# A change to a kernel

A Trainium2 kernel in Tile for eight cores. Each change is traced through the code before it is run; then its result is given, and at the end why.

## The inputs

From the reference program:

~~~python
kernel_name = 'mk_macaron_d1_jaxref_r4_a2a419'
~~~

The reference program's inputs, by name, type and shape, before any split over the cores:

~~~text
L0_attn_x: bfloat16 [4, 2048, 256]
L0_attn_Wq: bfloat16 [256, 256]
L0_attn_bq: bfloat16 [256]
L0_attn_Wk: bfloat16 [256, 256]
L0_attn_bk: bfloat16 [256]
L0_attn_Wv: bfloat16 [256, 256]
L0_attn_bv: bfloat16 [256]
L0_attn_Wo: bfloat16 [256, 256]
L0_attn_bo: bfloat16 [256]
L0_ffn_router_w: bfloat16 [256, 8]
L0_ffn_w1: bfloat16 [256, 1024]
L0_ffn_b1: bfloat16 [1024]
L0_ffn_w2: bfloat16 [1024, 256]
L0_ffn_b2: bfloat16 [256]
~~~

## The kernel

This version passes the check below. Lines that stand in the diff are not repeated here, as marked.

~~~python
import numpy as np
import ml_dtypes
import concourse.bass as bass
import concourse.tile as tile
from concourse import mybir
from concourse.libnrt import PhysicalAddress, logical_to_physical_core_id
from concourse.kernels.custom_comms.operand import get_peer_info
ACT = mybir.ActivationFunctionType
ALU = mybir.AluOpType
AX = mybir.AxisListType
F32 = mybir.dt.float32
BF = mybir.dt.bfloat16
ET = mybir.EngineType
P = 128
D = 256
NH = 16
NT = 8
CT = 4
CW = CT * P
NF = 8
SCALE = 0.25
EPS = 1e-5
GC0 = 0.7978845608028654
GC1 = 0.044715
def input_shard_spec():
    return {"L0_attn_x": (("core_a", "core_b"), "hbm", None)}
def _constants():
    half = 8
    inv = 1.0 / 10000.0 ** (np.arange(half, dtype=np.float32) / half)
    ang = np.outer(np.arange(2048, dtype=np.float32), inv)
    ang = np.concatenate([ang, ang], axis=-1)
    cs = np.concatenate([np.cos(ang), np.sin(ang)], axis=-1).astype(np.float32)
    table = np.zeros((8, 32, 1024), np.float32)
    for r in range(8):
        own = cs[(r % 2) * 1024 : (r % 2 + 1) * 1024]
        own = own.reshape(P, NT, 32).transpose(2, 1, 0).reshape(32, 1024)
        table[r] = own
    ident = np.eye(P, dtype=np.float32).astype(ml_dtypes.bfloat16)
# ... lines 39 to 45 stand in the diff
    for j in range(4):
        for d in range(16):
            sel[32 * j + d, 16 * j + d] = 1.0
        sel[32 * j + 16, 64 + j] = 1.0
    return table.reshape(256, 1024), ident, fold, sel
def _route(arm, dst_rank):
    rank = arm.logical % 8
    base = arm.logical - rank
    phys = logical_to_physical_core_id(base + dst_rank, arm.pa.node_id)
    info = get_peer_info(arm.pa, PhysicalAddress.from_phys(phys, node_id=arm.pa.node_id))
    return info.peer_pid, info.peer_routing_id, info.peer_dma_mask
def kernel(tc, ins, outs):
    nc = tc.nc
    table_np, ident_np, fold_np, sel_np = _constants()
    d_table = nc.inline_tensor(table_np, name="rope_table")
    d_ident = nc.inline_tensor(ident_np, name="ident_bf")
    d_fold = nc.inline_tensor(fold_np, name="fold_bf")
    d_sel = nc.inline_tensor(sel_np, name="sel_f32")
    pid = nc.sync.partition_id()
    x_in = ins["L0_attn_x"][0].rearrange("(p n) d -> p n d", n=NT)
    out_view = outs[0].rearrange("b (h p n) d -> (b h) p n d", h=2, n=NT)
    import contextlib
# ... lines 68 to 96 stand in the diff
        wraw = {}
        for k in ["Wk", "Wq", "Wv", "Wo"]:
# ... lines 99 to 209 stand in the diff
                for i in range(2):
                    for o in range(2):
                        nc.tensor.transpose(ps[:, i, o * P : (o + 1) * P], wraw[k][:, o, i * P : (i + 1) * P], ident[:])
# ... lines 213 to 257 stand in the diff
                    cc.remote_dma(kT[2 + c][:], kT[c][:], remote_sem=recv, pid=peer_pid, routing_id=rid, dma_engine_mask=mask)
# ... lines 259 to 339 stand in the diff
~~~

## The check

Each version is built for the chip and then run in the instruction-level simulator with its race detector on. The run must end, and the outputs must be finite and agree with the reference within bounds. A version can fail by a data race, a semaphore race, a deadlock, NaN or inf, wrong values, a read of memory that it has not written, or a refusal by the build. The simulator fills memory that was never written with NaN and refuses most reads of bytes that still belong to an earlier tile. Tile gives a tile its slot at its first write; tiles of one tag take their slots in the order in which the code first writes them, while other ready work may be reordered; a deadlock over slots is found when the kernel is built.

## Change 1, to the kernel above

~~~diff
--- before.py
+++ after.py
@@ -39,7 +39,7 @@
     fold = np.zeros((P, P), np.float32)
     for p in range(P):
         for m in range(P):
-            if p // 32 == m // 32 and m % 32 < 16 and (p % 32) % 16 == m % 32:
+            if p // 32 == m // 32 and p % 16 == m % 16:
                 fold[p, m] = 1.0
     fold = fold.astype(ml_dtypes.bfloat16)
     sel = np.zeros((P, 68), np.float32)
@@ -68,29 +68,36 @@
     with contextlib.ExitStack() as es:
         cp = es.enter_context(tc.sbuf_pool(name="const", bufs=1))
         wp = es.enter_context(tc.sbuf_pool(name="work", bufs=2))
-        ptp = es.enter_context(tc.sbuf_pool(name="pt", bufs=4))
-        ps_s = es.enter_context(tc.psum_pool(name="ps_s", bufs=2))
-        ps_a = es.enter_context(tc.psum_pool(name="ps_a", bufs=2))
-        ps_m = es.enter_context(tc.psum_pool(name="ps_m", bufs=2))
+        ptp = es.enter_context(tc.sbuf_pool(name="pt", bufs=6))
+        ps_s = es.enter_context(tc.psum_pool(name="ps_s", bufs=3))
+        ps_a = es.enter_context(tc.psum_pool(name="ps_a", bufs=1))
+        ps_m = es.enter_context(tc.psum_pool(name="ps_m", bufs=1))
         def ctile(shape, dt, name):
             return cp.tile(shape, dt, name=name, tag=name)
         def pmisc(shape, dt, name):
             return ps_m.tile(shape, dt, name=name, tag="misc")
-        xs = []
-        for c in range(2):
-            xt = ctile([P, CT, D], BF, f"x{c}")
-            nc.sync.dma_start(out=xt[:], in_=x_in[:, c * CT : (c + 1) * CT, :])
-            xs.append(xt)
+        def pbig(shape, dt, name):
+            return ps_s.tile(shape, dt, name=name, tag="s")
+        xp = [ctile([P, CT, D], BF, f"x{c}") for c in range(2)]
+        nc.sync.dma_start(out=xp[0][:], in_=x_in[:, 0:CT, :])
         ident = ctile([P, P], BF, "ident")
         nc.scalar.dma_start(out=ident[:], in_=d_ident[:, :])
         w1 = ctile([P, 2, 1024], BF, "w1")
         nc.scalar.dma_start(out=w1[:], in_=ins["L0_ffn_w1"].rearrange("(c p) f -> p c f", p=P))
-        w2 = ctile([P, NF, D], BF, "w2")
-        nc.scalar.dma_start(out=w2[:], in_=ins["L0_ffn_w2"].rearrange("(c p) f -> p c f", p=P))
         rw = ctile([P, 2, 8], BF, "rw")
         nc.sync.dma_start(out=rw[:], in_=ins["L0_ffn_router_w"].rearrange("(c p) f -> p c f", p=P))
         b1r = ctile([NF, P], BF, "b1r")
         nc.sync.dma_start(out=b1r[:], in_=ins["L0_ffn_b1"][:].rearrange("(t p) -> t p", p=P))
+        w2 = ctile([P, NF, D], BF, "w2")
+        nc.scalar.dma_start(out=w2[:], in_=ins["L0_ffn_w2"].rearrange("(c p) f -> p c f", p=P))
+        nc.sync.dma_start(out=xp[1][:], in_=x_in[:, CT:, :])
+        rope = ctile([P, 1024], F32, "rope")
+        for j in range(4):
+            nc.sync.dma_start(out=rope[32 * j : 32 * j + 32, :], in_=d_table[bass.ds(pid * 32, 32), :])
+        fold = ctile([P, P], BF, "fold")
+        nc.sync.dma_start(out=fold[:], in_=d_fold[:, :])
+        sel = ctile([P, 68], F32, "sel")
+        nc.sync.dma_start(out=sel[:], in_=d_sel[:, :])
         rows = ctile([1, 5, D], BF, "rows")
         for i, k in enumerate(["L0_ffn_b2", "L0_attn_bq", "L0_attn_bk", "L0_attn_bv", "L0_attn_bo"]):
             nc.gpsimd.dma_start(out=rows[0:1, i, :], in_=ins[k][:].unsqueeze(0))
@@ -99,111 +106,148 @@
             t = ctile([P, 2, D], BF, f"raw{k}")
             nc.gpsimd.dma_start(out=t[:], in_=ins[f"L0_attn_{k}"].rearrange("(c p) f -> p c f", p=P))
             wraw[k] = t
-        rope = ctile([P, 1024], F32, "rope")
-        for j in range(4):
-            nc.sync.dma_start(out=rope[32 * j : 32 * j + 32, :], in_=d_table[bass.ds(pid * 32, 32), :])
-        fold = ctile([P, P], BF, "fold")
-        nc.sync.dma_start(out=fold[:], in_=d_fold[:, :])
-        sel = ctile([P, 68], F32, "sel")
-        nc.sync.dma_start(out=sel[:], in_=d_sel[:, :])
         ones = ctile([1, CW], BF, "ones")
         nc.vector.memset(ones[:], 1.0)
         nhalf = ctile([P, CT], F32, "nhalf")
         nc.gpsimd.memset(nhalf[:], -0.5)
-        va = []
-        for c in range(4):
-            t = ctile([P, CT, NH, 32], BF, f"va{c}")
-            va.append(t)
+        warm = ctile([P, CW], BF, "warm")
+        nc.vector.memset(warm[:], 0.0)
+        va = [ctile([P, CT, NH, 32], BF, f"va{c}") for c in range(4)]
         for c in range(2):
             nc.gpsimd.memset(va[c][:, :, :, 16:32], 1.0)
         kT = [ctile([P, 4, CW], BF, f"kT{c}") for c in range(4)]
         qT = [ctile([P, 4, CW], BF, f"qT{c}") for c in range(2)]
-        b1ps = pmisc([P, NF], BF, "b1ps")
-        nc.tensor.transpose(b1ps[:], b1r[:], ident[:NF, :NF])
         b1 = ctile([P, NF], F32, "b1")
-        nc.vector.tensor_copy(b1[:], b1ps[:])
-        def layernorm(src, dst, tag):
+        wT = {}
+        bqk = {k: ctile([P, 4], F32, f"P{k}") for k in ("bq", "bk")}
+        bvb = ctile([P, D], F32, "bvb")
+        x1 = [ctile([P, CT, D], F32, f"x1_{c}") for c in range(2)]
+        x2 = ctile([P, NT, D], F32, "x2")
+        part = [ctile([P, CW], F32, f"part{g}") for g in range(4)]
+        recs = ctile([P, 4, NT, 4], F32, "recs")
+        def layernorm(src, dst, n, tag):
             st = wp.tile([P, CT, 6], F32, name=f"st{tag}", tag="st")
             mv = wp.tile([P, CT, 2], F32, name=f"mv{tag}", tag="mv")
             rs = wp.tile([P, CT], F32, name=f"rs{tag}", tag="rs")
-            for t in range(CT):
+            for t in range(n):
                 nc.vector.bn_stats(st[:, t, :], src[:, t, :])
                 nc.vector.bn_aggr(mv[:, t, :], st[:, t, :])
-            nc.gpsimd.tensor_scalar(rs[:], mv[:, :, 1], EPS, None, op0=ALU.add)
-            nc.gpsimd.tensor_tensor(rs[:], rs[:], nhalf[:], op=ALU.pow)
-            for t in range(CT):
+            nc.gpsimd.tensor_scalar(rs[:, :n], mv[:, :n, 1], EPS, None, op0=ALU.add)
+            nc.gpsimd.tensor_tensor(rs[:, :n], rs[:, :n], nhalf[:, :n], op=ALU.pow)
+            for t in range(n):
                 nc.vector.tensor_scalar(
                     dst[:, t, :], src[:, t, :], mv[:, t, 0:1], rs[:, t : t + 1],
                     op0=ALU.subtract, op1=ALU.mult,
                 )
-        def transposed(src, tag):
-            dst = wp.tile([P, 2, CW], BF, name=f"tT{tag}", tag="tT")
-            ps = pmisc([P, 2, CW], BF, f"tp{tag}")
+        def transposed(src, n, tag, split=False):
+            w = n * P
+            dst = wp.tile([P, 2, w], BF, name=f"tT{tag}", tag=f"tT{n}")
+            ps = pmisc([P, 2, w], BF, f"tp{tag}")
             for c in range(2):
-                for t in range(CT):
+                for t in range(n):
                     nc.tensor.transpose(ps[:, c, t * P : (t + 1) * P], src[:, t, c * P : (c + 1) * P], ident[:])
-            nc.vector.tensor_copy(dst[:], ps[:])
+                if split and c == 1:
+                    nc.scalar.copy(dst[:, c, :], ps[:, c, :])
+                elif split:
+                    nc.vector.tensor_copy(dst[:, c, :], ps[:, c, :])
+            if not split:
+                nc.vector.tensor_copy(dst[:], ps[:])
             return dst
-        def router(xnT, tag):
-            lp = pmisc([P, CT, 8], F32, f"lp{tag}")
-            for t in range(CT):
+        def router_mm(xnT, n, tag, lp):
+            for t in range(n):
                 for c in range(2):
                     nc.tensor.matmul(lp[:, t, :], lhsT=xnT[:, c, t * P : (t + 1) * P], rhs=rw[:, c, :],
                                      start=(c == 0), stop=(c == 1))
             m = wp.tile([P, CT, 1], F32, name=f"rm{tag}", tag="rm")
             l = wp.tile([P, CT, 8], F32, name=f"rl{tag}", tag="rl")
+            nc.vector.tensor_reduce(m[:, :n], lp[:, :n], axis=AX.X, op=ALU.max)
+            nc.vector.tensor_tensor(l[:, :n], lp[:, :n], m[:, :n].to_broadcast([P, n, 8]), op=ALU.subtract)
+            return l
+        def router_exp(l, n, tag):
             e = wp.tile([P, CT, 8], F32, name=f"re{tag}", tag="re")
+            nc.scalar.activation(e[:, :n], l[:, :n], ACT.Exp)
+            return e
+        def router_w(e, n, tag):
             z = wp.tile([P, CT, 1], F32, name=f"rz{tag}", tag="rz")
             top = wp.tile([P, CT, 8], F32, name=f"rt{tag}", tag="rt")
             w = wp.tile([P, CT, 1], F32, name=f"rw{tag}", tag="rwt", bufs=4)
-            nc.vector.tensor_reduce(m[:], lp[:], axis=AX.X, op=ALU.max)
-            nc.vector.tensor_tensor(l[:], lp[:], m[:].to_broadcast([P, CT, 8]), op=ALU.subtract)
-            nc.scalar.activation(e[:], l[:], ACT.Exp)
-            nc.vector.tensor_reduce(z[:], e[:], axis=AX.X, op=ALU.add)
-            nc.vector.reciprocal(z[:], z[:])
-            nc.vector.tensor_tensor(e[:], e[:], z[:].to_broadcast([P, CT, 8]), op=ALU.mult)
-            for t in range(CT):
+            nc.vector.tensor_reduce(z[:, :n], e[:, :n], axis=AX.X, op=ALU.add)
+            nc.vector.reciprocal(z[:, :n], z[:, :n])
+            nc.vector.tensor_tensor(e[:, :n], e[:, :n], z[:, :n].to_broadcast([P, n, 8]), op=ALU.mult)
+            for t in range(n):
                 nc.vector.max(top[:, t, :], e[:, t, :])
-            nc.vector.tensor_tensor(z[:], top[:, :, 0:1], top[:, :, 1:2], op=ALU.add)
-            nc.vector.reciprocal(z[:], z[:])
-            nc.vector.tensor_tensor(top[:, :, 0:2], top[:, :, 0:2], z[:].to_broadcast([P, CT, 2]), op=ALU.mult)
-            nc.vector.scalar_tensor_tensor(w[:], top[:, :, 0:1], 0.0, top[:, :, 1:2], op0=ALU.add, op1=ALU.add)
-            nc.vector.tensor_scalar(w[:], w[:], 0.5, None, op0=ALU.mult)
+            nc.vector.tensor_tensor(z[:, :n], top[:, :n, 0:1], top[:, :n, 1:2], op=ALU.add)
+            nc.vector.reciprocal(z[:, :n], z[:, :n])
+            nc.vector.tensor_tensor(top[:, :n, 0:2], top[:, :n, 0:2], z[:, :n].to_broadcast([P, n, 2]), op=ALU.mult)
+            nc.vector.scalar_tensor_tensor(w[:, :n], top[:, :n, 0:1], 0.0, top[:, :n, 1:2], op0=ALU.add, op1=ALU.add)
+            nc.vector.tensor_scalar(w[:, :n], w[:, :n], 0.5, None, op0=ALU.mult)
             return w
-        def ffn(src, dst, tag, direct):
-            xn = wp.tile([P, CT, D], BF, name=f"xn{tag}", tag="xn")
-            layernorm(src, xn, tag)
-            xnT = transposed(xn, tag)
-            hT = wp.tile([P, NF, CW], BF, name=f"hT{tag}", tag="hT")
+        def ffn2_mm(ps, hT, t):
             for f in range(NF):
-                ps = pmisc([P, CW], F32, f"hp{tag}{f}")
-                for c in range(2):
-                    nc.tensor.matmul(ps[:], lhsT=w1[:, c, f * P : (f + 1) * P], rhs=xnT[:, c, :],
-                                     start=(c == 0), stop=(c == 1))
-                if direct:
-                    nc.scalar.activation(hT[:, f, :], ps[:], ACT.Gelu_apprx_tanh, bias=b1[:, f : f + 1])
-                else:
-                    u = wp.tile([P, CW], BF, name=f"gu{tag}{f}", tag="gu")
-                    v = wp.tile([P, CW], BF, name=f"gv{tag}{f}", tag="gv")
-                    th = wp.tile([P, CW], BF, name=f"gt{tag}{f}", tag="gt")
-                    nc.vector.tensor_scalar(u[:], ps[:], b1[:, f : f + 1], None, op0=ALU.add)
-                    nc.vector.tensor_tensor(v[:], u[:], u[:], op=ALU.mult)
-                    nc.vector.tensor_scalar(v[:], v[:], GC1, 1.0, op0=ALU.mult, op1=ALU.add)
-                    nc.vector.tensor_tensor(v[:], v[:], u[:], op=ALU.mult)
-                    nc.scalar.activation(th[:], v[:], ACT.Tanh, scale=GC0)
-                    nc.vector.tensor_scalar(th[:], th[:], 1.0, 0.5, op0=ALU.add, op1=ALU.mult)
-                    nc.vector.tensor_tensor(hT[:, f, :], th[:], u[:], op=ALU.mult)
-            w = router(xnT, tag)
-            for t in range(CT):
-                ps = pmisc([P, D], F32, f"fp{tag}{t}")
-                for f in range(NF):
-                    nc.tensor.matmul(ps[:], lhsT=hT[:, f, t * P : (t + 1) * P], rhs=w2[:, f, :],
-                                     start=(f == 0), stop=False)
-                nc.tensor.matmul(ps[:], lhsT=ones[:, :P], rhs=rows[0:1, 0, :], start=False, stop=True)
-                nc.vector.scalar_tensor_tensor(dst[:, t, :], ps[:], w[:, t, :], src[:, t, :],
-                                               op0=ALU.mult, op1=ALU.add)
-        x1 = [ctile([P, CT, D], F32, f"x1_{c}") for c in range(2)]
-        wT = {}
+                nc.tensor.matmul(ps, lhsT=hT[:, f, t * P : (t + 1) * P], rhs=w2[:, f, :], start=(f == 0), stop=False)
+                if f % 2 == 1:
+                    yield 1
+            nc.tensor.matmul(ps, lhsT=ones[:, :P], rhs=rows[0:1, 0, :], start=False, stop=True)
+        def run(gen):
+            for _ in gen:
+                pass
+        def hidden_direct(xnT, n, tag):
+            w = n * P
+            hT = wp.tile([P, NF, w], BF, name=f"hT{tag}", tag=f"hT{n}", bufs=2 if n == 4 else 1)
+            k = 512 // w
+            for f0 in range(0, NF, 2 * k):
+                ps = pbig([P, 2, k, w], F32, f"hp{tag}{f0}")
+                for a in range(2):
+                    for b in range(k):
+                        f = f0 + a * k + b
+                        for c in range(2):
+                            nc.tensor.matmul(ps[:, a, b, :], lhsT=w1[:, c, f * P : (f + 1) * P], rhs=xnT[:, c, :],
+                                             start=(c == 0), stop=(c == 1))
+                for a in range(2):
+                    for b in range(k):
+                        f = f0 + a * k + b
+                        nc.scalar.activation(hT[:, f, :], ps[:, a, b, :], ACT.Gelu_apprx_tanh, bias=b1[:, f : f + 1])
+            return hT
+        def hidden_tanh(xnT, n, tag, out):
+            w = n * P
+            hT = wp.tile([P, NF, w], BF, name=f"hT{tag}", tag=f"hT{n}", bufs=2 if n == 4 else 1)
+            u = wp.tile([P, NF, w], BF, name=f"gu{tag}", tag=f"gu{n}", bufs=1)
+            k = 512 // w
+            s = 2 * k
+            th = {}
+            def tanh_part(f0):
+                v = wp.tile([P, s, w], BF, name=f"gv{tag}{f0}", tag="gv")
+                uu = u[:, f0 : f0 + s, :]
+                nc.vector.tensor_tensor(v[:], uu, uu, op=ALU.mult)
+                nc.vector.tensor_scalar(v[:], v[:], GC1, 1.0, op0=ALU.mult, op1=ALU.add)
+                nc.vector.tensor_tensor(v[:], v[:], uu, op=ALU.mult)
+                th[f0] = v
+            def finish_part(f0):
+                t = wp.tile([P, s, w], BF, name=f"gt{tag}{f0}", tag="gt")
+                nc.scalar.activation(t[:], th[f0][:], ACT.Tanh, scale=GC0)
+                nc.vector.tensor_scalar(t[:], t[:], 1.0, 0.5, op0=ALU.add, op1=ALU.mult)
+                nc.vector.tensor_tensor(hT[:, f0 : f0 + s, :], t[:], u[:, f0 : f0 + s, :], op=ALU.mult)
+            pend = None
+            for f0 in range(0, NF, k):
+                ps = pmisc([P, k, w], F32, f"hp{tag}{f0}")
+                for b in range(k):
+                    f = f0 + b
+                    for c in range(2):
+                        nc.tensor.matmul(ps[:, b, :], lhsT=w1[:, c, f * P : (f + 1) * P], rhs=xnT[:, c, :],
+                                         start=(c == 0), stop=(c == 1))
+                nc.vector.tensor_tensor(u[:, f0 : f0 + k, :], ps[:],
+                                        b1[:, f0 : f0 + k].unsqueeze(2).to_broadcast([P, k, w]), op=ALU.add)
+                if pend is not None and f0 % s == 0:
+                    finish_part(pend)
+                    pend = None
+                if f0 % s == s - k:
+                    pend = f0 + k - s
+                    tanh_part(pend)
+                yield 99
+            yield 99
+            finish_part(pend)
+            yield 99
+            out.append(hT)
         def prep_weights():
             for k in ["Wk", "Wq", "Wv", "Wo"]:
                 ps = pmisc([P, 2, D], BF, f"wps{k}")
@@ -213,45 +257,64 @@
                 if k in ("Wk", "Wq"):
                     t = ctile([P, 2, NH, 32], BF, f"T{k}")
                     v = ps[:].rearrange("p c (h d) -> p c h d", d=16)
-                    nc.vector.tensor_copy(t[:, :, :, 0:16], v)
-                    nc.vector.tensor_scalar(t[:, :, :, 16:24], v[:, :, :, 8:16], -1.0, None, op0=ALU.mult)
-                    nc.vector.tensor_copy(t[:, :, :, 24:32], v[:, :, :, 0:8])
+                    nc.scalar.copy(t[:, :, :, 0:16], v)
+                    nc.scalar.activation(t[:, :, :, 16:24], v[:, :, :, 8:16], ACT.Copy, scale=-1.0)
+                    nc.scalar.copy(t[:, :, :, 24:32], v[:, :, :, 0:8])
                 else:
                     t = ctile([P, 2, D], BF, f"T{k}")
-                    nc.vector.tensor_copy(t[:], ps[:])
+                    nc.scalar.copy(t[:], ps[:])
                 wT[k] = t
+        def prep_bias():
+            ps = pmisc([P, 8], F32, "bps")
             for i, k in ((1, "bq"), (2, "bk")):
                 t = ctile([1, NH, 32], BF, f"T{k}")
                 v = rows[0:1, i, :].rearrange("p (h d) -> p h d", d=16)
-                nc.vector.tensor_copy(t[:, :, 0:16], v)
-                nc.vector.tensor_scalar(t[:, :, 16:24], v[:, :, 8:16], -1.0, None, op0=ALU.mult)
-                nc.vector.tensor_copy(t[:, :, 24:32], v[:, :, 0:8])
-                wT[k] = t
-        def project(c):
-            xn = wp.tile([P, CT, D], BF, name=f"an{c}", tag="xn")
-            layernorm(x1[c], xn, f"a{c}")
-            xnT = transposed(xn, f"a{c}")
-            for dst, wk, bk in ((kT[c], "Wk", "bk"), (qT[c], "Wq", "bq")):
+                nc.gpsimd.tensor_copy(t[:, :, 0:16], v)
+                nc.gpsimd.tensor_scalar(t[:, :, 16:24], v[:, :, 8:16], -1.0, None, op0=ALU.mult)
+                nc.gpsimd.tensor_copy(t[:, :, 24:32], v[:, :, 0:8])
                 for g in range(4):
-                    ps = pmisc([P, CW], F32, f"pj{wk}{c}{g}")
+                    nc.tensor.matmul(ps[:, 4 * (i - 1) + g : 4 * (i - 1) + g + 1], lhsT=t[0:1, 4 * g : 4 * g + 4, :],
+                                     rhs=ones[0:1, 0:1], start=True, stop=True)
+            nc.scalar.copy(bqk["bq"][:], ps[:, 0:4])
+            nc.scalar.copy(bqk["bk"][:], ps[:, 4:8])
+            ps = pmisc([P, D], F32, "bvps")
+            nc.tensor.matmul(ps[:], lhsT=ones[0:1, :P], rhs=rows[0:1, 3, :], start=True, stop=True)
+            nc.scalar.copy(bvb[:], ps[:])
+        def k_group(c, g, xnT, pool):
+            ps = pool([P, CW], F32, f"pk{c}{g}")
+            for i in range(2):
+                nc.tensor.matmul(ps[:], lhsT=wT["Wk"][:, i, 4 * g : 4 * g + 4, :], rhs=xnT[:, i, :],
+                                 start=(i == 0), stop=(i == 1))
+            nc.vector.scalar_tensor_tensor(kT[c][:, g, :], ps[:], bqk["bk"][:, g : g + 1],
+                                           rope[:, c * CW : (c + 1) * CW], op0=ALU.add, op1=ALU.mult)
+            yield 2
+        def q_group(c, g, xnT, pool):
+            ps = pool([P, CW], F32, f"pq{c}{g}")
+            for i in range(2):
+                nc.tensor.matmul(ps[:], lhsT=wT["Wq"][:, i, 4 * g : 4 * g + 4, :], rhs=xnT[:, i, :],
+                                 start=(i == 0), stop=(i == 1))
+            r = wp.tile([P, CW], BF, name=f"rp{c}{g}", tag="rp")
+            nc.vector.scalar_tensor_tensor(r[:], ps[:], bqk["bq"][:, g : g + 1],
+                                           rope[:, c * CW : (c + 1) * CW], op0=ALU.add, op1=ALU.mult)
+            yield 99
+            ps = pool([P, CW], F32, f"pf{c}{g}")
+            nc.tensor.matmul(ps[:], lhsT=fold[:], rhs=r[:], start=True, stop=True)
+            nc.vector.tensor_copy(qT[c][:, g, :], ps[:])
+            yield 1
+        def v_proj(c, xnT, pool):
+            for t0 in range(0, CT, 2):
+                ps = pool([P, 2, D], F32, f"pv{c}{t0}")
+                for b in range(2):
+                    t = t0 + b
                     for i in range(2):
-                        nc.tensor.matmul(ps[:], lhsT=wT[wk][:, i, 4 * g : 4 * g + 4, :], rhs=xnT[:, i, :],
-                                         start=(i == 0), stop=False)
-                    nc.tensor.matmul(ps[:], lhsT=wT[bk][0:1, 4 * g : 4 * g + 4, :], rhs=ones[:], start=False, stop=True)
-                    r = wp.tile([P, CW], BF, name=f"rp{wk}{c}{g}", tag="rp")
-                    nc.vector.tensor_tensor(r[:], ps[:], rope[:, c * CW : (c + 1) * CW], op=ALU.mult)
-                    ps2 = pmisc([P, CW], F32, f"pf{wk}{c}{g}")
-                    nc.tensor.matmul(ps2[:], lhsT=fold[:], rhs=r[:], start=True, stop=True)
-                    nc.vector.tensor_copy(dst[:, g, :], ps2[:])
-            for t in range(CT):
-                ps = pmisc([P, D], F32, f"pv{c}{t}")
-                for i in range(2):
-                    nc.tensor.matmul(ps[:], lhsT=xnT[:, i, t * P : (t + 1) * P], rhs=wT["Wv"][:, i, :],
-                                     start=(i == 0), stop=False)
-                nc.tensor.matmul(ps[:], lhsT=ones[:, :P], rhs=rows[0:1, 3, :], start=False, stop=True)
-                nc.vector.tensor_copy(va[c][:, t, :, 0:16], ps[:].rearrange("p (h d) -> p h d", d=16))
+                        nc.tensor.matmul(ps[:, b, :], lhsT=xnT[:, i, t * P : (t + 1) * P], rhs=wT["Wv"][:, i, :],
+                                         start=(i == 0), stop=(i == 1))
+                    nc.vector.tensor_tensor(va[c][:, t, :, 0:16], ps[:, b, :].rearrange("p (h d) -> p h d", d=16),
+                                            bvb[:].rearrange("p (h d) -> p h d", d=16), op=ALU.add)
+                yield 2
         def exchange(c):
-            with tc.collective(replica_groups=[list(range(8))], shared_outs=[kT[2 + c][:], va[2 + c][:]], sems=1, alternate_barrier_sems=True) as cc:
+            with tc.collective(replica_groups=[list(range(8))], shared_outs=[kT[2 + c][:], va[2 + c][:]], sems=1,
+                               alternate_barrier_sems=True) as cc:
                 (recv,) = cc.sems
                 for arm in tc.SwitchCoreId([ET.Pool], n=128):
                     peer_pid, rid, mask = _route(arm, (arm.logical % 8) ^ 1)
@@ -259,81 +322,239 @@
                     cc.remote_dma(va[2 + c][:], va[c][:], remote_sem=recv, pid=peer_pid, routing_id=rid, dma_engine_mask=mask)
                     n = 2 * bin(mask).count("1")
                     cc.wait_inc(recv, n, acquire=[kT[2 + c][:], va[2 + c][:]])
-        def attend(qb, g, kts, acc, name):
-            for i, kt in enumerate(kts):
-                kc, kk = divmod(kt, CT)
-                for jp in range(2):
-                    s = ps_s.tile([P, 2, CW], F32, name=f"s{name}_{i}_{jp}", tag="s")
-                    for jj in range(2):
-                        j = 2 * jp + jj
-                        nc.tensor.matmul(s[:, jj, :], lhsT=kT[kc][32 * j : 32 * j + 32, g, kk * P : (kk + 1) * P],
-                                         rhs=qT[qb][32 * j : 32 * j + 32, g, :], start=True, stop=True,
-                                         tile_position=(32 * j, 0))
-                    pt = ptp.tile([P, 2, CW], BF, name=f"p{name}_{i}_{jp}", tag="pt")
-                    nc.scalar.activation(pt[:], s[:], ACT.Exp, scale=SCALE)
-                    for jj in range(2):
-                        j = 2 * jp + jj
-                        nc.tensor.matmul(acc[32 * j : 32 * j + 32, :], lhsT=va[kc][:, kk, 4 * g + j, :],
-                                         rhs=pt[:, jj, :], start=(i == 0), stop=(i == len(kts) - 1),
-                                         tile_position=(0, 32 * j))
-        def normalize(fin, ctx, g, name):
-            ps = pmisc([P, CT, 68], F32, f"nz{name}")
-            for t in range(CT):
-                nc.tensor.matmul(ps[:, t, :], lhsT=fin[:, t * P : (t + 1) * P], rhs=sel[:], start=True, stop=True)
-            rec = wp.tile([P, CT, 4, 1], F32, name=f"rec{name}", tag="rec")
-            nc.vector.reciprocal(rec[:], ps[:, :, 64:68].unsqueeze(3))
-            nc.vector.tensor_tensor(
-                ctx[:, :, g * 64 : (g + 1) * 64].rearrange("p t (j d) -> p t j d", d=16),
-                ps[:, :, 0:64].rearrange("p t (j d) -> p t j d", d=16),
-                rec[:].to_broadcast([P, CT, 4, 16]), op=ALU.mult)
-        x2 = [ctile([P, CT, D], F32, f"x2_{c}") for c in range(2)]
-        yb = [ctile([P, CT, D], BF, f"y_{c}") for c in range(2)]
-        rbuf = [ctile([P, 7, CT, D], BF, f"rbuf{c}") for c in range(2)]
-        def out_proj(c, ctx):
-            cT = transposed(ctx, f"c{c}")
-            for t in range(CT):
-                ps = pmisc([P, D], F32, f"po{c}{t}")
-                for i in range(2):
-                    nc.tensor.matmul(ps[:], lhsT=cT[:, i, t * P : (t + 1) * P], rhs=wT["Wo"][:, i, :],
-                                     start=(i == 0), stop=False)
-                nc.tensor.matmul(ps[:], lhsT=ones[:, :P], rhs=rows[0:1, 4, :], start=False, stop=True)
-                nc.vector.tensor_tensor(x2[c][:, t, :], ps[:], x1[c][:, t, :], op=ALU.add)
-        def gather(c):
-            with tc.collective(replica_groups=[list(range(8))], shared_outs=[rbuf[c][:]], sems=1, alternate_barrier_sems=True) as cc:
+        def gather(y, rbuf, t0, n):
+            with tc.collective(replica_groups=[list(range(8))], shared_outs=[rbuf[:]], sems=1,
+                               alternate_barrier_sems=True) as cc:
                 (recv,) = cc.sems
                 for arm in tc.SwitchCoreId([ET.Pool, ET.SP], n=128):
                     rank = arm.logical % 8
                     if rank == 0:
                         total = 0
-                        phys0 = logical_to_physical_core_id(arm.logical, arm.pa.node_id)
                         for r in range(1, 8):
                             src = PhysicalAddress.from_phys(
                                 logical_to_physical_core_id(arm.logical + r, arm.pa.node_id), node_id=arm.pa.node_id)
                             total += bin(get_peer_info(src, arm.pa).peer_dma_mask).count("1")
                         cc.wait_entry_barrier(synchronizes=[])
-                        cc.wait_inc(recv, total, acquire=[rbuf[c][:]])
-                        nc.sync.dma_start(out=out_view[0][:, c * CT : (c + 1) * CT, :], in_=yb[c][:])
+                        cc.wait_inc(recv, total, acquire=[rbuf[:]])
+                        nc.sync.dma_start(out=out_view[0][:, t0 : t0 + n, :], in_=y[:])
                         for r in range(1, 8):
-                            nc.sync.dma_start(out=out_view[r][:, c * CT : (c + 1) * CT, :], in_=rbuf[c][:, r - 1])
+                            nc.sync.dma_start(out=out_view[r][:, t0 : t0 + n, :], in_=rbuf[:, r - 1])
                     else:
                         peer_pid, rid, mask = _route(arm, 0)
-                        cc.remote_dma(rbuf[c][:, rank - 1], yb[c][:], remote_sem=recv, pid=peer_pid, routing_id=rid,
+                        cc.remote_dma(rbuf[:, rank - 1], y[:], remote_sem=recv, pid=peer_pid, routing_id=rid,
                                       dma_engine_mask=mask)
-        ffn(xs[0], x1[0], "f0", True)
-        prep_weights()
-        project(0)
-        exchange(0)
-        ffn(xs[1], x1[1], "f1", True)
-        project(1)
-        exchange(1)
-        for qb in range(2):
-            ctx = wp.tile([P, CT, D], BF, name=f"ctx{qb}", tag="ctx")
+        def mk_batches():
+            out = []
+            def seg(name, q0, n, kts, partial):
+                m = 512 // n
+                for g in range(4):
+                    for i in range(0, len(kts), m):
+                        out.append(dict(seg=name, q0=q0, n=n, g=g, kts=kts[i : i + m], first=i == 0,
+                                        last=i + m >= len(kts), partial=partial))
+            seg(0, 0, 512, list(range(0, 4)), 0)
+            seg(1, 0, 512, list(range(8, 12)), 1)
+            seg(2, 0, 512, list(range(4, 8)) + list(range(12, 16)), 2)
+            seg(3, 512, 256, list(range(16)), None)
+            seg(4, 768, 128, list(range(16)), None)
+            seg(5, 896, 128, list(range(16)), None)
+            for k, b in enumerate(out):
+                b["id"] = k
+            return out
+        batches = mk_batches()
+        acc_now = [None]
+        def emit_qk(b):
+            n, g = b["n"], b["g"]
+            tiles = [pbig([P, 2, CW], F32, f"s{b['id']}_{x}") for x in range(2)]
+            for m, kt in enumerate(b["kts"]):
+                kc, kk = divmod(kt, CT)
+                for j in range(4):
+                    nc.tensor.matmul(tiles[j // 2][:, j % 2, m * n : (m + 1) * n],
+                                     lhsT=kT[kc][32 * j : 32 * j + 32, g, kk * P : (kk + 1) * P],
+                                     rhs=qT[b["q0"] // CW][32 * j : 32 * j + 32, g, b["q0"] % CW : b["q0"] % CW + n],
+                                     start=True, stop=True, tile_position=(32 * j, 0))
+            b["s"] = tiles
+        def emit_exp(b):
+            b["p"] = []
+            for x in range(2):
+                pt = ptp.tile([P, 2, CW], BF, name=f"p{b['id']}_{x}", tag="pt")
+                nc.scalar.activation(pt[:], b["s"][x][:], ACT.Exp, scale=SCALE)
+                b["p"].append(pt)
+        def emit_pv(b):
+            n, g = b["n"], b["g"]
+            if b["first"]:
+                acc_now[0] = ps_a.tile([P, CW], F32, name=f"acc{b['id']}", tag="acc")
+            acc = acc_now[0]
+            for m, kt in enumerate(b["kts"]):
+                kc, kk = divmod(kt, CT)
+                for j in range(4):
+                    nc.tensor.matmul(acc[32 * j : 32 * j + 32, :n], lhsT=va[kc][:, kk, 4 * g + j, :],
+                                     rhs=b["p"][j // 2][:, j % 2, m * n : (m + 1) * n],
+                                     start=(b["first"] and m == 0), stop=(b["last"] and m == len(b["kts"]) - 1),
+                                     tile_position=(0, 32 * j))
+            if not b["last"]:
+                return None
+            with tc.high_priority():
+                if b["partial"] == 0:
+                    nc.vector.tensor_copy(part[g][:], acc[:])
+                    return None
+                if b["partial"] == 1:
+                    nc.vector.tensor_tensor(part[g][:], acc[:], part[g][:], op=ALU.add)
+                    return None
+                fin = wp.tile([P, CW], F32, name=f"fin{b['id']}", tag="fin", bufs=4)
+                if b["partial"] == 2:
+                    nc.vector.tensor_tensor(fin[:], acc[:], part[g][:], op=ALU.add)
+                else:
+                    nc.vector.tensor_copy(fin[:, :n], acc[:, :n])
+                return fin
+        ctx_of = {}
+        def norm_gen(fin, t0, n, g, name):
+            if g == 0:
+                ctx_of[t0] = wp.tile([P, n, D], BF, name=f"ctx{name}", tag=f"ctx{n}", bufs=1)
+            ctx = ctx_of[t0]
+            yield 99
+            ps = pmisc([P, n, 68], F32, f"nz{name}{g}")
+            for t in range(n):
+                nc.tensor.matmul(ps[:, t, :], lhsT=fin[:, t * P : (t + 1) * P], rhs=sel[:], start=True, stop=True)
+            rec = recs[:, g, t0 : t0 + n, :]
+            nc.vector.reciprocal(rec, ps[:, :, 64:68])
+            nc.vector.tensor_tensor(
+                ctx[:, :, g * 64 : (g + 1) * 64].rearrange("p t (j d) -> p t j d", d=16),
+                ps[:, :, 0:64].rearrange("p t (j d) -> p t j d", d=16),
+                rec.unsqueeze(3).to_broadcast([P, n, 4, 16]), op=ALU.mult)
+            yield 99
+        def finish_gen(t0, n, direct, rbuf):
+            tag = f"q{t0}"
+            ctx = ctx_of[t0]
+            cT = transposed(ctx, n, f"c{tag}")
+            yield 99
+            for a in range(0, n, 2):
+                k = min(2, n - a)
+                ps = pmisc([P, k, D], F32, f"po{tag}{a}")
+                for b in range(k):
+                    t = a + b
+                    for i in range(2):
+                        nc.tensor.matmul(ps[:, b, :], lhsT=cT[:, i, t * P : (t + 1) * P], rhs=wT["Wo"][:, i, :],
+                                         start=(i == 0), stop=False)
+                    nc.tensor.matmul(ps[:, b, :], lhsT=ones[:, :P], rhs=rows[0:1, 4, :], start=False, stop=True)
+                T = t0 + a
+                nc.vector.tensor_tensor(x2[:, T : T + k, :], ps[:], x1[T // CT][:, T % CT : T % CT + k, :], op=ALU.add)
+                yield 99
+            src = x2[:, t0 : t0 + n, :]
+            xn = wp.tile([P, n, D], BF, name=f"xn{tag}", tag=f"xn{n}", bufs=2 if n == 4 else 1)
+            layernorm(src, xn, n, tag)
+            yield 99
+            yield 99
+            if n > 2:
+                yield 99
+            xnT = transposed(xn, n, tag)
+            yield 99
+            lp = pmisc([P, CT, 8], F32, f"lp{tag}")
+            l = router_mm(xnT, n, tag, lp)
+            yield 99
+            e = router_exp(l, n, tag)
+            w = router_w(e, n, tag)
+            if direct:
+                hT = hidden_direct(xnT, n, tag)
+            else:
+                o = []
+                yield from hidden_tanh(xnT, n, tag, o)
+                hT = o[0]
+            y = wp.tile([P, n, D], BF, name=f"y{tag}", tag=f"y{tag}", bufs=1)
+            for t in range(n):
+                ps = pmisc([P, D], F32, f"fp{tag}{t}")
+                yield from ffn2_mm(ps[:], hT, t)
+                nc.vector.scalar_tensor_tensor(y[:, t, :], ps[:], w[:, t, :], x2[:, t0 + t, :],
+                                               op0=ALU.mult, op1=ALU.add)
+                yield 99
+            gather(y, rbuf, t0, n)
+        def start_gen(an):
+            for g in (1, 2, 3):
+                yield from k_group(0, g, an, pmisc)
+                if g == 1:
+                    yield from q_group(0, 1, an, pmisc)
+            exchange(0)
+            yield from q_group(0, 2, an, pmisc)
+            yield from q_group(0, 3, an, pmisc)
+        def chunk1_gen(hT, w):
+            for t0 in range(0, CT, 2):
+                ps = pmisc([P, 2, D], F32, f"fpB{t0}")
+                for b in range(2):
+                    yield from ffn2_mm(ps[:, b, :], hT, t0 + b)
+                for b in range(2):
+                    nc.vector.scalar_tensor_tensor(x1[1][:, t0 + b, :], ps[:, b, :], w[:, t0 + b, :], xp[1][:, t0 + b, :],
+                                                   op0=ALU.mult, op1=ALU.add)
+                yield 99
+            xn = wp.tile([P, CT, D], BF, name="anB", tag="xn4")
+            layernorm(x1[1], xn, CT, "aB")
+            yield 99
+            yield 99
+            yield 99
+            an = transposed(xn, CT, "aB")
+            yield 99
             for g in range(4):
-                acc = ps_a.tile([P, CW], F32, name=f"acc{qb}{g}", tag="acc")
-                attend(qb, g, list(range(16)), acc, f"{qb}{g}")
-                fin = wp.tile([P, CW], F32, name=f"fin{qb}{g}", tag="fin")
-                nc.vector.tensor_copy(fin[:], acc[:])
-                normalize(fin, ctx, g, f"{qb}{g}")
-            out_proj(qb, ctx)
-            ffn(x2[qb], yb[qb], f"g{qb}", qb == 1)
-            gather(qb)
+                yield from k_group(1, g, an, pmisc)
+            yield from v_proj(1, an, pmisc)
+            exchange(1)
+            for g in range(4):
+                yield from q_group(1, g, an, pmisc)
+        rbufs = {t0: ctile([P, 7, n, D], BF, f"rbuf{t0}") for t0, n in ((0, 4), (4, 2), (6, 1), (7, 1))}
+        with tc.manual_schedule(engines={ET.PE, ET.Activation}):
+            wps = pbig([P, 2, CW], F32, "warmps")
+            for i in range(8):
+                nc.tensor.matmul(wps[:, i % 2, :], lhsT=warm[:, :P], rhs=warm[:], start=True, stop=True)
+            b1ps = pmisc([P, NF], BF, "b1ps")
+            nc.tensor.transpose(b1ps[:], b1r[:], ident[:NF, :NF])
+            nc.vector.tensor_copy(b1[:], b1ps[:])
+            xn = wp.tile([P, CT, D], BF, name="xnA", tag="xn4")
+            layernorm(xp[0], xn, CT, "A")
+            xnT = transposed(xn, CT, "A", split=True)
+            lp = pmisc([P, CT, 8], F32, "lpA")
+            l = router_mm(xnT, CT, "A", lp)
+            hA = hidden_direct(xnT, CT, "A")
+            xnB = wp.tile([P, CT, D], BF, name="xnB", tag="xn4")
+            layernorm(xp[1], xnB, CT, "B")
+            e = router_exp(l, CT, "A")
+            w = router_w(e, CT, "A")
+            ps = pbig([P, CT, D], F32, "fpA")
+            for t in range(CT):
+                run(ffn2_mm(ps[:, t, :], hA, t))
+                nc.vector.scalar_tensor_tensor(x1[0][:, t, :], ps[:, t, :], w[:, t, :], xp[0][:, t, :],
+                                               op0=ALU.mult, op1=ALU.add)
+            xn = wp.tile([P, CT, D], BF, name="anA", tag="anA", bufs=1)
+            layernorm(x1[0], xn, CT, "aA")
+            xnTB = transposed(xnB, CT, "B")
+            lp = pmisc([P, CT, 8], F32, "lpB")
+            l = router_mm(xnTB, CT, "B", lp)
+            hB = hidden_direct(xnTB, CT, "B")
+            eB = router_exp(l, CT, "B")
+            prep_weights()
+            prep_bias()
+            an = transposed(xn, CT, "aA", split=True)
+            run(k_group(0, 0, an, pmisc))
+            run(q_group(0, 0, an, pmisc))
+            run(v_proj(0, an, pbig))
+            wB = router_w(eB, CT, "B")
+            queue = [start_gen(an), chunk1_gen(hB, wB)]
+            def pump(budget):
+                while queue and budget > 0:
+                    try:
+                        budget -= next(queue[0])
+                    except StopIteration:
+                        queue.pop(0)
+            seg_t = {2: (0, 4), 3: (4, 2), 4: (6, 1), 5: (7, 1)}
+            emit_qk(batches[0])
+            for k, b in enumerate(batches):
+                emit_exp(b)
+                if k + 1 < len(batches):
+                    emit_qk(batches[k + 1])
+                fin = emit_pv(b)
+                if fin is not None:
+                    t0, n = seg_t[b["seg"]]
+                    queue.append(norm_gen(fin, t0, n, b["g"], f"n{t0}"))
+                    if b["g"] == 3:
+                        def late(t0=t0, n=n, direct=(t0 == 7)):
+                            yield from finish_gen(t0, n, direct, rbufs[t0])
+                        queue.append(late())
+                pump(3 if k < 32 else 2)
+            while queue:
+                pump(1000)
~~~

### Trace

1. The diff, in its order.
- `fold`: condition now `p % 16 == m % 16` within a quadrant, so columns 16 to 31 are filled too.
- Pools: `pt` 4 to 6; `ps_s` 2 to 3, `ps_a` 2 to 1, `ps_m` 2 to 1.
- Loads reordered. New const tiles: `warm`, `bqk`, `bvb`, `part`, `recs`, one `x2`, four `rbufs`.
- `layernorm`, `transposed`, router and FFN take `n`, with tags per size (`tT{n}`, `xn{n}`, `hT{n}`, `gu{n}`, `ctx{n}`, `y{tag}`).
- K and Q: bias now fused with RoPE. K is no longer folded; Q is.
- Attention is cut into batches, with a queue of generators pumped between them, under `manual_schedule` on PE and Activation.
- `gather` runs four times, for t0 = 0, 4, 6, 7.

2. Fold algebra. Previously both K and Q were folded to 16 rows: sum over d of (k_d cos + k'_d sin)(q_d cos + q'_d sin). Now K keeps its 32 products and Q is folded and duplicated into both halves. The 32-row contraction is (first + second half of K) times folded Q, the same value. Closed.

3. PSUM space. `pbig` tiles are at most [2, 512] F32 = 4 KiB, two banks, times 3 = 6. `acc` takes 1 bank. `misc` is at most 2048 B, 1 bank. Total 8 of 8, which fits. In `hidden_direct`, n=1 gives k=4 and [2,4,128] F32 = 4096 B. In `hidden_tanh`, k*w = 512 is always one bank.

4. PSUM rules. In `emit_qk`, j=0,1,2,3 write four different banks, so no two row tiles of one batch share a bank. In `emit_pv` each j owns a quadrant, and `start` is set only at the group's first matmul. `ffn2_mm` pairs in one bank run one group after another. Closed by `start=(b["first"] and m == 0)`.

5. Batches: segments 0 and 1 have 16 each (0-15, 16-31), segment 2 has 32 (32-63), segment 3 has 32 (64-95), segments 4 and 5 have 16 each (96-111, 112-127). Is kT written before `emit_qk` names it? Pump k=0: k_group(0,1), first half of q_group(0,1). k=1: qT group 1, k_group 2. k=2: k_group 3, `exchange(0)`, q(0,2) begins. k=3: `emit_qk` of batch 4 reads group 1, written. Group 2 of Q ends at k=3 and group 3 at k=4, before batches 8 and 12.

6. Chunk 1. FFN steps take k=4 to 10, layernorm and its waits 11 to 13, transpose 14, K groups 15 and 16, V 17, `exchange(1)` 18, Q to 22. Batch 32 is named at k=31. Closed. Received kT[2], va[2] come from `exchange(0)` at k=2, before batch 16.

7. SBUF, const pool, bytes per partition.
- `rbufs`: 7 × (4+2+1+1) × 512 = 28672. `x0`,`x1` inputs: 4096. Running 32768.
- `w1` 4096, `w2` 4096, `rope` 4096: 45056.
- `rows` 2560, four raw weights 4096: 51712. `ones`, `warm` 2048: 53760.
- `va` 16384, `kT` 16384, `qT` 8192: 94720.
- `TWk`,`TWq` 4096, `TWv`,`TWo` 2048: 100864.
- `x1_0`,`x1_1` 8192, `x2` 8192, `part` 8192: 125440.
- `recs` 512, `Tbq`,`Tbk` 2048, `bvb` 1024: 129024.
- `ident` 256, `fold` 256, `b1r` 256, `sel` 272, `rw` 32, `b1` 32, `nhalf` 16, `bqk` 32: 130176.
One-partition tiles still reserve their bytes on every partition.

8. SBUF, work pool (two buffers unless given).
- `tT4` 4096, `tT2` 2048, `tT1` 1024: 7168.
- `xn4` 4096, `xn2` 1024, `xn1` 512, `anA` 2048: 14848.
- `hT4` 16384, `hT2` 4096, `hT1` 2048: 37376.
- `gu4` 8192, `gu2` 4096, `gu1` 2048: 51712.
- `gv` 4096, `gt` 4096: 59904. `rp` 2048: 61952.
- `fin` 4 × 2048 = 8192: 70144.
- `ctx4`, `ctx2`, `ctx1` 3584: 73728. Four `y` tags 4096: 77824.
- Statistics and router tiles, about 1180: 79000.
The `pt` pool is 6 × 2048 = 12288.

9. Total: 130176 + 79000 + 12288 = 221464 B, about 216.3 KiB. The Trainium skill's SBUF page gives 224 KiB active and about 208 KiB (212992 B) usable on trn2 after the 16 KiB DMA-descriptor scratch. The excess is about 8470 B. Could a pool be closed before another opens? No: all are entered in one `ExitStack` and live together. Could sized tags share? No: `hT4`, `hT2` and `hT1` are separate tags, and so are `gu4`, `gu2` and `gu1`. Padding only adds. The suspicion stands: by the stated limit the three pools do not fit, `pt` being the one opened last.

10. Is there a slot cycle on `fin`, with bufs=4? Fins appear at k = 39, 47, 55, 63, then 71, 79, 87, 95, then 99, 103, 107, 111, then 115. Each is freed by the `nz` matmul in `norm_gen`. The n=4 `finish_gen` starts at k=65: 8 steps (65-72), `hidden_tanh` 10 steps (73-82), FFN output 3 pumps per t (83-94). At k=95 it gathers and norm(4,0) starts. Norms of segment 3 occupy 95 to 102; fin99 reuses fin71, read at k=96, so that one closes.

11. The n=2 `finish_gen` then starts at k=103: transpose, output projection, two layernorm steps, transpose and router take 103-108, `hidden_tanh` 109-114, FFN output 115-120. norm(6,0), which reads fin99, emits its matmul at k=122. At k=115, fins 99, 103, 107 and 111 still hold all four slots, so fin115 waits for fin99. Batch 116 opens a new `acc` with bufs=1, which waits for fin115's copy to read the old one. That PV matmul precedes the `nz` matmul in the code's order, and PE is under `manual_schedule`. If that keeps PE in code order, the wait is a cycle.

12. Other places. GpSimd's new operands (`rows`, `t`, `rs`) are in SBUF. ScalarE reads of PSUM in `prep_weights` are allowed. `part[g]` is written in segment 0 before segment 1 adds to it. `warm` is memset before its matmuls. `recs` slices are each written before being read. The two `hT1` users run in queue order.

13. Ranking. The space excess is the same on every schedule and concerns placement of the pools, needed whatever the instruction order. The `fin`/`acc` cycle is the second fault; it rests on PE keeping code order and needs a schedule to be formed. Both end at the build. The forecast is a refusal for lack of SBUF, with the slot deadlock as the main rival should the build schedule before it places the pools or allow more than 208 KiB.

Verdict before the run: the build refuses it (chance of passing: 6 in 100).

### Result

The version was refused by the build.

~~~text
ValueError: Not enough space for pool "pt" with 12 kb per partition, max_allocated=0 in MemoryType.SB. There was 3.34375 kb per partition left
Pool allocated at kernel.py:83
~~~

## Trying a fix

Steps 8 and 9 found it: pool "pt" needs 12 KiB where 3.34375 KiB is left, so 8.65625 KiB is missing. The sized tags of `hT` and `gu` cost 12 KiB beyond their largest tiles; one tag each suffices. Step 11's `fin` cycle needs enough slots too.

~~~diff
--- before.py
+++ after.py
@@ -194,5 +194,5 @@
         def hidden_direct(xnT, n, tag):
             w = n * P
-            hT = wp.tile([P, NF, w], BF, name=f"hT{tag}", tag=f"hT{n}", bufs=2 if n == 4 else 1)
+            hT = wp.tile([P, NF, w], BF, name=f"hT{tag}", tag="hT", bufs=2)
             k = 512 // w
             for f0 in range(0, NF, 2 * k):
@@ -211,6 +211,6 @@
         def hidden_tanh(xnT, n, tag, out):
             w = n * P
-            hT = wp.tile([P, NF, w], BF, name=f"hT{tag}", tag=f"hT{n}", bufs=2 if n == 4 else 1)
-            u = wp.tile([P, NF, w], BF, name=f"gu{tag}", tag=f"gu{n}", bufs=1)
+            hT = wp.tile([P, NF, w], BF, name=f"hT{tag}", tag="hT", bufs=2)
+            u = wp.tile([P, NF, w], BF, name=f"gu{tag}", tag="gu", bufs=1)
             k = 512 // w
             s = 2 * k
@@ -401,9 +401,9 @@
                     nc.vector.tensor_tensor(part[g][:], acc[:], part[g][:], op=ALU.add)
                     return None
-                fin = wp.tile([P, CW], F32, name=f"fin{b['id']}", tag="fin", bufs=4)
                 if b["partial"] == 2:
-                    nc.vector.tensor_tensor(fin[:], acc[:], part[g][:], op=ALU.add)
-                else:
-                    nc.vector.tensor_copy(fin[:, :n], acc[:, :n])
+                    nc.vector.tensor_tensor(part[g][:], acc[:], part[g][:], op=ALU.add)
+                    return part[g]
+                fin = wp.tile([P, n], F32, name=f"fin{b['id']}", tag=f"fin{n}", bufs=4 if n == 256 else 8)
+                nc.vector.tensor_copy(fin[:], acc[:, :n])
                 return fin
         ctx_of = {}
~~~

The shared tags give back 12 KiB, so 15.34375 KiB stands before "pt" and 3.34375 KiB after it. Segment 2 ends in `part[g]`; four 1024 B and eight 512 B `fin` slots keep the 8192 B and are never reused, which removes step 11's cycle. The shared tiles follow one another in queue order. What remains is a fault that the refusal hid, perhaps in the six collectives or the batch order, so passing is likely but not sure. Chance of passing: 77 in 100.

The patched version passed the check.

The run confirms that one `hT` tag and one `gu` tag make room for the unchanged `pt` pool, and that the build and the simulator then accept the version, which was not run on a chip. It cures the shortage. Given up are the separate slots per size; the four `finish_gen` parts already follow one another in `queue`. The `fin` hunk was not tested alone, so step 11's cycle is not proven by the run.

## Why change 1 failed

The rule is the build's capacity check: pools open together in one `ExitStack` add up, and a tag takes its largest tile times `bufs`. The refusal reports the shortage at the pool opened last in SBUF, and the SBUF size in the Trainium skill supports the limit. Before the change there were single `hT` and `gu` tags, `gu` tiles of only [128, 512], two `fin` slots, no `part`, and a `pt` of 8192 B. Raising `pt` added only 4096 B, less than the shortage.

On a chip. The build refuses this version, so no program exists and nothing reaches a chip.

The trace in hindsight. Steps 7 to 9 decided it: 221464 B is roughly 8,500 B over about 208 KiB, against a shortage of 8864 B in the refusal; the few hundred bytes between them are likely padding and rounding in the sums, and the limit being only about 208 KiB. The limit of about 208 KiB is consistent with that.

The cycle over `fin` and `acc` in steps 10 and 11 follows from the printed code if PE keeps code order, but the build stopped earlier, so it was never run. The patched version removes its condition: segment 2 returns `part[g]`, and four `fin256` and eight `fin128` slots serve four and eight tiles, so no such slot is waited for.

To carry over. When a change adds tiles or tags, enlarges a tag's largest tile or raises `bufs`, add up every live pool in bytes per partition against the usable SBUF before following schedules.
